# A change to a kernel

A Trainium2 kernel in raw Bass. Each change is traced through the code before it is run; then its result is given, and at the end why.

## The inputs

From the reference program:

~~~python
kernel_name = 'mk_gnn_preln_d2_gnn_r8_27dfb2'
~~~

The reference program's inputs, by name, type and shape:

~~~text
x: float32 [6250, 512]
src: int32 [100000]
dst: int32 [100000]
L0_gnn_W_src: float32 [512, 512]
L0_gnn_b_src: float32 [512]
L0_gnn_W_dst: float32 [512, 512]
L0_gnn_b_dst: float32 [512]
L0_gnn_W_val: float32 [512, 512]
L0_gnn_b_val: float32 [512]
L0_gnn_attn_l: float32 [8, 64]
L0_gnn_attn_r: float32 [8, 64]
L1_gnn_W1: float32 [512, 512]
L1_gnn_b1: float32 [512]
L1_gnn_W2: float32 [512, 512]
L1_gnn_b2: float32 [512]
~~~

## The kernel

This version passes the check below. Parts that the changes do not touch are left out, as marked.

~~~python
import numpy as np
import concourse.bass as bass
from concourse import mybir
from contextlib import ExitStack
F32 = mybir.dt.float32
BF16 = mybir.dt.bfloat16
F16 = mybir.dt.float16
I32 = mybir.dt.int32
ALU = mybir.AluOpType
ACT = mybir.ActivationFunctionType
AX = mybir.AxisListType
ds = bass.ds
P = 128
N, E, D, H = 6250, 100000, 512, 8
F = D // H
KC = D // P
TILES = -(-N // P)
NP = TILES * P
LAST = N - (TILES - 1) * P
J = -(-E // P)
EP = J * P
SLOTS = 8
BANKS = 4
HALF = D // 2 + H
AW = D + H
class Cut:
    def __init__(self, chunks):
        self.chunks = chunks
        self.edges = chunks * P
        self.groups = EP // self.edges
        self.slots = SLOTS // chunks
        unroll = 2 * self.slots
# ... lines 33 to 39 stand in the diff
XL = 8
OS = 8
# ... lines 42 to 48 stand in the diff
EL_BATCHES = 18
J0 = EL_BATCHES * EB
PCOLS = J - J0
# ... lines 52 to 54 left out
NA = -(-TILES // KT)
# ... lines 56 to 60 left out
class Step:
    def __init__(self, k, j, count, inner, turn=None):
        self.k, self.j, self.count, self.inner, self.turn = k, j, count, inner, turn
    def live(self, lag=0):
        return self.inner or 0 <= self.k - lag < self.count
    def past(self, n, lag=0):
        return self.inner or self.k - lag >= n
def pipelined(eng, count, unroll, lag, body, tail=0):
    lo = -(-(lag + unroll) // unroll) * unroll
    hi = lo + (count - tail - lo) // unroll * unroll
    for k in range(lo):
        body(Step(k, k % unroll, count, False, k // unroll))
    with eng.Fori(0, (hi - lo) // unroll) as i:
        for j in range(unroll):
            body(Step(i * unroll + (lo + j), j, count, True, i + lo // unroll))
    for k in range(hi, count + lag):
        body(Step(k, k % unroll, count, False, k // unroll))
def build(nc, x, src, dst, W_src, b_src, W_dst, b_dst, W_val, b_val, attn_l, attn_r, W1, b1, W2, b2, out):
    ctx = ExitStack()
    with ctx:
        def sb(name, shape, dt=F32):
            return ctx.enter_context(nc.sbuf_tensor(name, shape, dt))
        def ps(name, shape):
            return ctx.enter_context(nc.psum_tensor(name, shape, F32))
        def sem(name):
            return ctx.enter_context(nc.semaphore(name))
        def dram(name, shape, dt=F32):
            return nc.dram_tensor(name, shape, dt, kind="Internal").ap()
        src_rows = dram("src_rows", [GROUPS, GE], I32)
        dst_rows = dram("dst_rows", [GROUPS, GE], I32)
# ... lines 91 to 99 stand in the diff
        h2_tab = dram("h2_tab", [NP, D])
        h3_tab = dram("h3_tab", [NP, D])
        big = sb("big", [P, TILES * AW])
        edge = sb("edge", [P, 2 * J * H])
        rows_w = sb("rows_w", [P, SLOTS, AW])
# ... lines 105 to 115 left out
        gidx = [sb(f"gidx{c.chunks}", [P, c.blocks], I32) for c in (GAT, GCN)]
# ... lines 117 to 121 left out
        std = sb("std", [P, 2])
        rstd = sb("rstd", [P, 2])
        nmr = sb("nmr", [P, 2])
# ... lines 125 to 135 stand in the diff
        dinv = sb("dinv", [P, TILES])
        ind = sb("ind", [P, TILES])
        small = sb("small", [P, 8, TILES])
        er_idx = sb("er_idx", [P, TILES], I32)
        el_idx = sb("el_idx", [P, 2, EB], I32)
        el_rows = sb("el_rows", [P, 2, EB * H])
# ... lines 142 to 150 stand in the diff
        tail_st = sb("tail_st", [P, 2, H])
        carry = sb("carry", [P, H])
        el = edge[:, 0:J * H].rearrange("p (j h) -> p j h", h=H)
        top = edge[:, J * H:2 * J * H].rearrange("p (j h) -> p j h", h=H)
        w_step = edge[:, 0:SP * 2 * H].rearrange("p (w q) -> p w q", q=2 * H)
# ... lines 156 to 164 left out
        rows = rows_w[:, :, 0:D]
# ... lines 166 to 168 left out
        class Region:
            def __init__(self, ap):
                self.ap, self.at = ap, 0
            def __call__(self, n):
                self.at += n
                assert self.at <= self.ap.shape[1]
                return self.ap[:, self.at - n:self.at]
# ... lines 176 to 183 stand in the diff
        step_of = flat_rows[:, 0:GCN.blocks * P].bitcast(I32)
        g_from = [a.bitcast(BF16).rearrange("p (g n) -> p g n", n=c.blocks * P) for a, c in (
            (edge[:, 0:GAT.blocks ** 2 * P // 2], GAT),
            (flat_rows[:, GCN.blocks * P:GCN.blocks * P + GCN.blocks ** 2 * P // 2], GCN))]
# ... lines 188 to 213 left out
        halves = [slice(half * (J // 2), (half + 1) * (J // 2)) for half in range(2)]
        b_i = [part(c.blocks * 2 * c.edges).bitcast(I32).rearrange("p (b s e) -> p b s e", b=c.blocks, s=2)
# ... lines 216 to 221 left out
        def first(t):
            return big[:, ds(t * D, D)]
        mm = [ps("mm0", [P, D]), ps("mm1", [P, D])]
        tr = [ps("tr0", [P, D]), ps("tr1", [P, D])]
        sm = [ps("sm0", [P, D]), ps("sm1", [P, D])]
# ... lines 227 to 233 stand in the diff
        borders_in, bval_in = sem("borders_in"), sem("bval_in")
        dve_setup, folded = sem("dve_setup"), sem("folded")
        x_in = [sem(f"x_in{c}") for c in range(TILES // XL + 1)]
        stat_set, ln_set, std_set, h_set, h_turned, hT_set, eler_set = map(sem, (
            "stat_set", "ln_set", "std_set", "h_set", "h_turned", "hT_set", "eler_set"))
        el_kept, er_zeroed, wval_in, v_sum, v_set, step_of_set = map(sem, (
            "el_kept", "er_zeroed", "wval_in", "v_sum", "v_set", "step_of_set"))
        v_kept = [sem("v_kept0"), sem("v_kept1")]
        el_in = [sem("el_in0"), sem("el_in1")]
        srcdst_in = [sem("srcdst_in0"), sem("srcdst_in1")]
        er_scattered, er_in, w_kept, el_idx_set, sc_idx_set = map(sem, (
            "er_scattered", "er_in", "w_kept", "el_idx_set", "sc_idx_set"))
        el_placed = sem("el_placed")
        w_in = [sem(f"w_in{k}") for k in range(GAT.blocks)]
        dve_prep, pe_prep, hot_set, hot_used, std_deg, er_idx_set, w_exp = map(sem, (
            "dve_prep", "pe_prep", "hot_set", "hot_used", "std_deg", "er_idx_set", "w_exp"))
        w_turned, w_placed, e_set, big_zeroed = map(sem, ("w_turned", "w_placed", "e_set", "big_zeroed"))
# ... lines 251 to 270 stand in the diff
        x1_kept = [sem("x1_kept0"), sem("x1_kept1")]
        mids = []
        for n in ("gcn1", "gcn2"):
            mids.append(dict(
                w_in=sem(f"{n}_w_in"), y_set=sem(f"{n}_y_set"), h_set=sem(f"{n}_h_set"), turned=sem(f"{n}_turned"),
                hT_set=sem(f"{n}_hT_set"), summed=sem(f"{n}_summed"), tab_set=sem(f"{n}_tab_set"),
                seeded=sem(f"{n}_seeded"), kept=[sem(f"{n}_kept0"), sem(f"{n}_kept1")]))
        b_in = [sem("b1_in"), sem("b2_in")]
        y_set, out_set = sem("y_set"), sem("out_set")
        x1_in = x_in + [sem(f"x1_in{n}") for n in range(len(x_in), OS)]
        x1_before = [16] * len(x_in) + [0] * (OS - len(x_in))
        x1_early_in, out_kept = sem("x1_early_in"), sem("out_kept")
        def slot_total(t, par, per=16):
            return (t - par) * (per // 2) + per
        def all_kept(eng, pair, per=16):
# ... lines 286 to 288 left out
        def wait_alone(name, eng, which, value):
            eng.wait_ge(which, value)
            eng.sem_inc(waits_passed[name], 1)
# ... lines 292 to 294 left out
        prep, pe_steps = [0], [0]
        marks = {}
        @block.vector
        def _(dve):
            def did(ins):
                prep[0] += 1
                ins.then_inc(dve_prep, 1)
                dve.wait_ge(dve_prep, prep[0])
            def issue(ins):
                prep[0] += 1
                ins.then_inc(dve_prep, 1)
# ... lines 306 to 314 left out
            for n, c in enumerate((GAT, GCN)):
# ... lines 316 to 318 left out
                counted, summed = first_i.bitcast(F32), last_i.bitcast(F32)
                did(dve.memset(row[:, 0, :], 1e6))
                did(dve.memset(row[:, 1, :], 0.0))
                did(dve.tensor_scalar(first_i, first_i, 7, None, ALU.arith_shift_right))
                did(dve.tensor_scalar(last_i, last_i, 7, None, ALU.arith_shift_right))
                did(dve.tensor_copy(row[:, 1, 0:G], first_i))
                did(dve.tensor_copy(row[:, 0, 0:G], last_i))
# ... lines 326 to 334 stand in the diff
                marks[f"groups{n}"] = prep[0]
            dve.wait_ge(fold_in, 96)
            for s, w in enumerate((W_src_sb, W_dst_sb)):
                if s:
                    dve.wait_ge(folded, 5)
                dve.tensor_tensor(fold, w[:, :, :], attn_sb[:, s, :].unsqueeze(1).to_broadcast([P, KC, D]),
                                  ALU.mult).then_inc(dve_setup, 1)
                dve.tensor_tensor(bfold[:, s, :], bsd_sb[:, s, :], attn_sb[:, s, :], ALU.mult).then_inc(dve_setup, 1)
# ... lines 343 to 350 left out
            for n, c in enumerate((GAT, GCN)):
# ... lines 352 to 357 left out
                marks[f"from{n}"] = prep[0]
                turned()
                cols = stepcols[n][:, :, :]
# ... lines 361 to 371 stand in the diff
                marks[f"slots{n}"] = prep[0]
                turned()
                did(dve.memset(slot_i[n][0:1, 0:LAG], 0))
                for lo in range(0, c.blocks * P, D):
                    hi = min(lo + D, c.blocks * P)
# ... lines 377 to 464 left out
            def pick(s):
# ... lines 466 to 477 left out
                if s.live(2):
# ... lines 479 to 481 left out
                    dve.tensor_tensor(picked[:, par, :, :, :],
                                      sum_ps[(s.j - 2) % 4][:, 0:Q * NA * H].rearrange("p (q a h) -> p q a h", q=Q, h=H),
                                      a_hot[:, par, :, :].unsqueeze(3).to_broadcast([P, Q, NA, H]),
                                      ALU.mult).then_inc(el_masked, 1)
                if s.live(3):
                    g, par = s.k - 3, (s.j - 3) % 2
                    dve.wait_ge(el_masked, g + 1)
                    dve.tensor_reduce(edge[:, ds(g * (Q * H) + J0 * H, Q * H)].rearrange("p (q h) -> p q h", h=H),
                                      picked[:, par, :, :, :].rearrange("p q a h -> p q h a"), AX.X, ALU.add).then_inc(el_picked, 1)
            pipelined(dve, PCOLS // Q, 4, 3, pick)
            dve.wait_ge(el_picked, PCOLS // Q)
            blocks = [(n, c, b) for n, c in enumerate((GAT, GCN)) for b in range(c.blocks)]
# ... lines 494 to 509 stand in the diff
                    to_turn(i + 1)
                n_w = min(P, c.steps - b * P)
# ... lines 512 to 522 stand in the diff
            dve.wait_ge(borders_in, 32)
            did(dve.tensor_copy(edgecols[:, :], edgecols_i[:, :]))
            did(dve.tensor_tensor(cont[:, 1:J], dst_f[:, 1:J], dst_f[:, 0:J - 1], ALU.is_equal))
            did(dve.tensor_tensor(cont[:, 0:1], dst_f[:, 0:1], edgecols[:, 0:1], ALU.is_equal))
            did(dve.tensor_tensor(cont[:, J:J + 1], dst_f[:, J - 1:J], edgecols[:, 1:2], ALU.is_equal))
# ... lines 528 to 588 left out
            for b in range(GAT.blocks):
                n_w = min(P, SP - b * P)
                for q in range(4):
                    i = 4 * b + q
                    dve.wait_ge(w_turned, i + 1)
                    dve.tensor_copy(w_step[:, b * P:b * P + n_w, 4 * q:4 * q + 4],
                                    tr[i % 2][:, :].rearrange("p (q w) -> p w q", q=4)[:, 0:n_w, :]).then_inc(w_placed, 1)
            dve.wait_ge(w_placed, 4 * GAT.blocks)
# ... lines 597 to 608 stand in the diff
                    if s.j % BANKS == 0:
                        _, offs[0] = nc.values_load_multi_w_load_instructions(
# ... lines 611 to 617 stand in the diff
                        o = offs[0][s.j % BANKS]
                        if weighted:
                            for half, bank_ps in enumerate((sum_ps[bank], half_ps[bank])):
                                part = big[:, ds(o + half * (AW // 2), AW // 2)]
# ... lines 622 to 628 stand in the diff
                if s.live(lag):
                    t, par = s.k - lag, (s.j - lag) % 2
                    dve.wait_ge(m["turned"], t + 1)
                    if s.past(2, lag):
                        dve.wait_ge(m["summed"], t - 1)
                    dve.tensor_copy(rows[:, 4 + par, :], tr[par][:, :]).then_inc(m["hT_set"], 1)
            dve.wait_ge(bval_in, 16)
            dve.wait_ge(agg[0]["acc_added"], 2 * SP)
# ... lines 637 to 703 left out
        def _(sp):
# ... lines 705 to 715 left out
            def load_firsts(n, c):
                by_group = dst_line.rearrange("(g e) -> g e", e=c.edges)
# ... lines 718 to 730 left out
            dst_flat = dst_line.rearrange("(p j) -> p j", j=J)
            sp.dma_start(dst_i, dst_flat).then_inc(dst_in, 16)
            sp.wait_ge(pad_set, 4)
            for c in range(TILES // XL):
# ... lines 735 to 762 stand in the diff
            sp.wait_ge(dve_prep, marks["er_zero"])
            sp.dma_start(er_tab[0:EP, :].rearrange("(p j) h -> p (j h)", j=J),
                         er.rearrange("p j h -> p (j h)")).then_inc(er_zeroed, 16)
            sp.wait_ge(dve_prep, marks["low_T"])
# ... lines 767 to 775 left out
            sp.dma_start(er.rearrange("p j h -> p (j h)"),
                         er_tab[0:EP, :].rearrange("(p j) h -> p (j h)", j=J)).then_inc(er_in, 16)
            by_part = w_tab.rearrange("g n -> (g n)").rearrange("(p n) -> p n", p=P)
            for half, at in enumerate(halves):
                at = slice(at.start * H, at.stop * H)
# ... lines 781 to 790 stand in the diff
                    sp.wait_ge(m["tab_set"], t + 1)
                    sp.dma_start(tab[ds(t * P, P), :], rows[:, 6 + par, :]).then_inc(m["kept"][par], 16)
            def residual(s):
                t, par = s.k, s.j
                if s.live():
                    if s.past(2):
                        sp.wait_ge(x1_set, t - 1)
                    if s.inner or t < TILES - 1:
                        sp.dma_start(rows[:, par, :], x[ds(t * P, P), :]).then_inc(xr_in[par], 16)
                    else:
                        sp.dma_start(rows[0:LAST, par, :], x[t * P:N, :]).then_inc(xr_in[par], 16)
                if s.live(2):
                    t = s.k - 2
                    sp.wait_ge(x1_set, t + 1)
                    sp.dma_start(x1_tab[ds(t * P, P), :], acc(t)).then_inc(x1_kept[par], 16)
                keep_table(mids[0], h2_tab, s, 6)
            pipelined(sp, TILES, 2, 6, residual, tail=1)
            sp.wait_ge(xb_set, TILES)
            sp.dma_start(bias[:, :], on_all(b1)).then_inc(b_in[0], 16)
# ... lines 810 to 849 stand in the diff
            for slot in range(OS):
                load_x1(slot, slot)
            def keep_early(s):
                t = s.k
                sp.wait_ge(out_set, t + 1)
                sp.dma_start(out[ds(t * P, P), :], acc(t)).then_inc(out_kept, 16)
            pipelined(sp, EARLY_X1, OS, 0, keep_early)
            def keep_late(s):
                t = s.k + EARLY_X1
                sp.wait_ge(out_set, t + 1)
                if s.inner or t < TILES - 1:
                    sp.dma_start(out[ds(t * P, P), :], acc(t)).then_inc(out_kept, 16)
# ... lines 862 to 868 left out
        def _(pool):
# ... lines 870 to 889 left out
            pool.wait_ge(h_set, TILES)
            for n, c in enumerate((GAT, GCN)):
# ... lines 892 to 899 stand in the diff
            pool.wait_ge(el_kept, 16)
            pool.wait_ge(edges_in, 16)
            def batch(s):
                g, b = s.k, s.j
                if s.live():
                    pool.tensor_copy(el_idx[:, b, :], src_flat[:, ds(g * EB, EB)]).then_inc(el_idx_set, 1)
                    wait_alone("pool", pool, el_idx_set, g + 1)
                    for n in range(EB):
                        pool.indirect_dma_start(
                            el_rows[:, b, n * H:(n + 1) * H], None, el_tab,
                            bass.IndirectOffsetOnAxis(ap=el_idx[:, b, n:n + 1], axis=0)).then_inc(el_in[b], 16)
                if s.live(1):
                    g, b = s.k - 1, (s.j - 1) % 2
                    wait_alone("pool", pool, el_in[b], (g - b) * (8 * EB) + 16 * EB)
                    pool.tensor_copy(edge[:, ds(g * (EB * H), EB * H)], el_rows[:, b, :]).then_inc(el_placed, 1)
# ... lines 915 to 935 left out
            for at in halves:
                pool.tensor_tensor(el[:, at, :], el[:, at, :], er[:, at, :], ALU.add).then_inc(e_set, 1)
            pool.memset(big[:, scanned:], 0.0).then_inc(big_zeroed, 1)
            pool.wait_ge(w_kept, 32)
            for b in range(GAT.blocks):
                if b >= 2:
                    pool.wait_ge(w_turned, 4 * (b - 1))
                pool.indirect_dma_start(w_rows[:, b % 2, :], None, w_tab,
                                        bass.IndirectOffsetOnAxis(ap=gidx[0][:, b:b + 1], axis=0)).then_inc(w_in[b], 16)
            def gather(tab, a):
                c = a["cut"]
                per = IDX // c.chunks
                def step(s):
                    w, u, b = s.k, s.j % c.slots, s.j // per
# ... lines 950 to 956 stand in the diff
                        pool.indirect_dma_start(
# ... lines 958 to 974 stand in the diff
            def seed(m, s, lag):
                if s.live(lag):
                    t, par = s.k - lag, (s.j - lag) % 2
                    wait_alone("pool", pool, m["tab_set"], t + 1)
                    pool.tensor_tensor(acc(t), rows[:, 6 + par, :], rows[:, 6 + par, :], ALU.add).then_inc(m["seeded"], 1)
            def residual(s):
                if s.live():
                    t, par = s.k, s.j
                    wait_alone("pool", pool, xr_scaled, t + 1)
                    wait_alone("pool", pool, xb_set, t + 1)
                    pool.tensor_tensor(acc(t), acc(t), rows[:, par, :], ALU.add).then_inc(x1_set, 1)
                if s.live(5):
                    t, par = s.k - 5, (s.j - 5) % 2
                    wait_alone("pool", pool, x1_kept[par], slot_total(t, par))
                seed(mids[0], s, 5)
# ... lines 990 to 1003 stand in the diff
            act.wait_ge(ln_set, 7)
            act.activation(ln[:, 3, :], ln[:, 1, :], ACT.Sqrt, bias=epsc[:, 0:1]).then_inc(std_set, 1)
            act.wait_ge(ln_set, 9)
            def first_layer(s):
                if s.live():
# ... lines 1009 to 1011 left out
                    act.activation(rows[:, 2 + par, :], first(t), ACT.Relu,
                                   bias=ln[:, 1, ds(t, 1)], scale=ln[:, 2, ds(t, 1)]).then_inc(h_set, 1)
                if s.live(2):
# ... lines 1015 to 1018 left out
                    act.activation(rows[:, par, 0:HALF], mm[par][:, 0:HALF], ACT.Copy).then_inc(v_set, 1)
                    act.activation(rows[:, par, HALF:D], sm[par][:, 0:D - HALF], ACT.Copy).then_inc(v_set, 1)
            pipelined(act, TILES, 2, 2, first_layer)
            act.wait_ge(dve_prep, marks["hist"])
            act.activation(small[:, 6, :], hist[:, :], ACT.Sqrt, bias=twoc[:, 0:1]).then_inc(std_deg, 1)
# ... lines 1024 to 1029 stand in the diff
                    n = s.k
                    if s.past(1):
                        act.wait_ge(a["onehot_set"], n)
                    for c in range(2):
                        act.activation(dist[:, c, :], iota[:, :], ACT.Abs,
                                       bias=a["ndrel"][:, ds(n * 2 + c, 1)]).then_inc(a["dist_set"], 1)
                    act.wait_ge(a["dist_set"], 2 * n + 2)
                    if s.past(2):
# ... lines 1038 to 1045 stand in the diff
                    t, par = s.k - lag, (s.j - lag) % 2
                    act.wait_ge(m["summed"], t + 1)
                    if s.past(2, lag):
                        act.wait_ge(m["seeded"], t - 1)
                        act.wait_ge(m["kept"][par], slot_total(t - 2, par))
                    act.activation(rows[:, 6 + par, :], mm[par][:, :], ACT.Copy).then_inc(m["tab_set"], 1)
# ... lines 1052 to 1078 left out
        def _(pe):
            pe.wait_ge(ident_set, 2)
            pe.wait_ge(dve_prep, marks["groups1"])
            for n, c in enumerate((GAT, GCN)):
                for v in range(2):
                    for g in range(c.blocks):
                        last = pe.matmul(sm[0][:, v * c.blocks + g:v * c.blocks + g + 1], g_row[n][:, v, g * P:(g + 1) * P],
# ... lines 1086 to 1088 left out
                for b in range(c.blocks):
                    for g in range(c.blocks):
                        last = pe.matmul(sm[1][:, 2 * b:2 * b + 2], g_from[n][:, g, b * P:(b + 1) * P], g_val[n][:, g, :],
# ... lines 1092 to 1094 left out
                for b in range(c.blocks):
                    last = pe.matmul(mm[b // BANKS][0:1, b % BANKS * P:(b % BANKS + 1) * P],
# ... lines 1097 to 1101 left out
            def turn(bank, slot, done):
                for k in range(KC):
                    last = nc.tensor.transpose(bank[:, k * P:(k + 1) * P], rows[:, slot, k * P:(k + 1) * P], ident[:, :])
                last.then_inc(done, 1)
            def product(bank, slot, rhs, done):
                for k in range(KC):
                    last = nc.tensor.matmul(bank, rows[:, slot, k * P:(k + 1) * P], rhs(k), start=(k == 0), stop=(k == KC - 1))
                last.then_inc(done, 1)
            def first_layer(s):
# ... lines 1111 to 1116 left out
                if s.live(1):
# ... lines 1118 to 1122 left out
                    for k in range(KC):
                        for half, bank in enumerate((mm[par], sm[par])):
                            last = pe.matmul(bank[:, 0:HALF], rows[:, 4 + par, k * P:(k + 1) * P],
                                             wmat[:, k, half * HALF:(half + 1) * HALF], start=(k == 0), stop=(k == KC - 1))
                    last.then_inc(v_sum, 1)
                if s.inner or s.k < HB:
                    b, par = s.k, s.j
                    pe.wait_ge(hot_set, 2 * b + 2)
                    for j in range(JB):
                        last = pe.matmul(hist_ps[:, 0:TILES], hot_low[:, par, j, :], hot_blk[:, par, j, :],
# ... lines 1133 to 1140 left out
            for b in range(PB):
                last = pe.transpose((misc, hist_ps)[b // 4][:, b % 4 * P:(b % 4 + 1) * P], low_f[:, b * P:(b + 1) * P], ident[:, :])
            last.then_inc(pe_prep, 1)
            def pick(s):
                g, par, bank = s.k, s.j % 2, s.j
# ... lines 1146 to 1148 left out
                for q in range(Q):
                    for kt in range(KT):
                        for part in range(3):
                            last = pe.matmul(sum_ps[bank][:, q * NA * H:(q + 1) * NA * H],
# ... lines 1153 to 1157 left out
            for c in (GAT, GCN):
                for b in range(c.blocks):
                    pe.wait_ge(dve_prep, marks[f"block{i}"])
                    for s in range(2):
                        for h in range(c.chunks):
                            last = pe.transpose(tr[i % 2][:, (c.chunks * s + h) * P:(c.chunks * s + h + 1) * P],
# ... lines 1164 to 1166 left out
            for n in range(3):
                pe.wait_ge(dve_prep, marks["ends"][n])
                for i in range(2):
                    last = pe.transpose(misc[0:H, i * P:(i + 1) * P], tail_st[:, i, :], ident[:, :])
                last.then_inc(pe_prep, 1)
                pe.wait_ge(dve_prep, marks["carried"][n])
                lo = 1 if n == 2 else 0
                pe.transpose(sm[1][:, 0:H], carry_row[:, 2, lo:lo + P], ident[0:H, 0:H]).then_inc(pe_prep, 1)
            for b in range(GAT.blocks):
                pe.wait_ge(w_in[b], 16)
                halves = w_rows[:, b % 2, :].rearrange("p (c e h) -> p c h e", c=2, h=H)
                for q in range(4):
                    i = 4 * b + q
                    if i >= 2:
                        pe.wait_ge(w_placed, i - 1)
                    for n in range(4):
                        c, h = divmod(4 * q + n, H)
                        last = pe.transpose(tr[i % 2][:, n * P:(n + 1) * P], halves[:, c, h, :], ident[:, :])
# ... lines 1185 to 1220 stand in the diff
                pe.wait_ge(m["w_in"], 16)
                def step(s):
                    if s.live(lag):
                        t, par = s.k - lag, (s.j - lag) % 2
                        pe.wait_ge(m["h_set"], t + 1)
                        if s.past(2, lag):
                            pe.wait_ge(m["hT_set"], t - 1)
                        turn(tr[par], 2 + par, m["turned"])
                    if s.live(lag + 1):
                        t, par = s.k - lag - 1, (s.j - lag - 1) % 2
                        pe.wait_ge(m["hT_set"], t + 1)
                        if s.past(2, lag + 1):
                            pe.wait_ge(m["tab_set"], t - 1)
# ... lines 1234 to 1240 stand in the diff
_INS = ["x", "src", "dst", "L0_gnn_W_src", "L0_gnn_b_src", "L0_gnn_W_dst", "L0_gnn_b_dst", "L0_gnn_W_val", "L0_gnn_b_val",
        "L0_gnn_attn_l", "L0_gnn_attn_r", "L1_gnn_W1", "L1_gnn_b1", "L1_gnn_W2", "L1_gnn_b2"]
def kernel(**inputs):
# ... lines 1244 to 1254 left out
~~~

## The check

Each version is built for the chip and then run in the instruction-level simulator with its race detector on. The run must end, and the outputs must be finite and agree with the reference within bounds. A version can fail by a data race, a semaphore race, a deadlock, NaN or inf, wrong values, a read of memory that it has not written, or a refusal by the build. The simulator fills memory that was never written with NaN and refuses most reads of bytes that still belong to an earlier tile.

## Change 1, to the kernel above

~~~diff
--- before.py
+++ after.py
@@ -33,7 +33,6 @@
         self.steps = -(-(self.groups + TILES - 1) // unroll) * unroll
         self.blocks = -(-self.steps // P)
 GAT, GCN = Cut(2), Cut(1)
-GPAD = -(-GCN.groups // 16) * 16
 GE = GAT.edges
 GROUPS = GAT.groups
 SP = GAT.steps
@@ -42,7 +41,8 @@
 EARLY_X1 = 2 * J * H // D // XL * XL
 IDX = 16
 LAG = 2
-FREED = 2
+PAIRS = 3
+WB = 12
 JB = 17
 HB = J // JB
 EB = 13
@@ -91,9 +91,6 @@
         el_tab = dram("el_tab", [NP, H])
         er_tab = dram("er_tab", [EP + NP, H])
         w_tab = dram("w_tab", [GROUPS, GE * H])
-        ends_tab = dram("ends_tab", [1, GCN.groups], I32)
-        need_tab = dram("need_tab", [GCN.blocks, P], I32)
-        slot_tab = dram("slot_tab", [GCN.blocks, P], I32)
         low_tab = dram("low_tab", [PB * P, P], F16)
         v_tab = dram("v_tab", [NP, D])
         x1_tab = dram("x1_tab", [NP, D])
@@ -125,11 +122,8 @@
         epsc = sb("epsc", [P, 1])
         twoc = sb("twoc", [P, 1])
         eler_hots = sb("eler_hots", [P, TILES * 2 * H])
-        src_flat = sb("src_flat", [P, GCN.steps], I32)
-        need_i = sb("need_i", [P, GCN.blocks], I32)
-        slotcol_i = sb("slotcol_i", [P, GCN.blocks], I32)
-        src_step = sb("src_step", [P, GAT.steps * 2], I32)
-        src_group = sb("src_group", [P, GPAD], I32)
+        src_flat = sb("src_flat", [P, J], I32)
+        src_step = [sb(f"src_step{c.chunks}", [P, c.steps * c.chunks], I32) for c in (GAT, GCN)]
         ndrel = [sb(f"ndrel{c.chunks}", [P, c.steps * c.chunks]) for c in (GAT, GCN)]
         slot_i = [sb(f"slot_i{c.chunks}", [1, 8 + c.blocks * P], I32) for c in (GAT, GCN)]
         hist = sb("hist", [P, TILES])
@@ -142,9 +136,6 @@
         sc_rows = sb("sc_rows", [P, SB, H])
         sc_idx = sb("sc_idx", [P, SB], I32)
         row_idx = sb("row_idx", [P, 2, IDX], I32)
-        need_row = ndrel[0][0:1, 0:GCN.steps].bitcast(I32)
-        ends_row = src_step[0:1, 0:GCN.groups]
-        slot_row = src_flat[0:1, 0:GCN.steps]
         edgecols_i = sb("edgecols_i", [P, 2], I32)
         edgecols = sb("edgecols", [P, 2])
         stepcols = [sb(f"stepcols{c.chunks}", [P, 6, c.blocks]) for c in (GAT, GCN)]
@@ -176,8 +167,8 @@
         part = Region(edge[:, :])
         fold = part(KC * D).rearrange("p (k n) -> p k n", k=KC)
         bfold = part(2 * D).rearrange("p (s n) -> p s n", s=2)
-        g_i = [[src_group[0:1, 0:GAT.groups], src_group[0:1, GAT.groups:2 * GAT.groups]],
-               [src_step[0:1, 0:GCN.groups], ndrel[0][0:1, 0:GCN.groups].bitcast(I32)]]
+        g_i = [[src_step[1][0:1, 0:GAT.groups], src_step[1][0:1, GAT.groups:2 * GAT.groups]],
+               [src_step[0][0:1, 0:GCN.groups], ndrel[0][0:1, 0:GCN.groups].bitcast(I32)]]
         g_row = [part(2 * c.blocks * P)[0:1, :].rearrange("p (s g) -> p s g", s=2) for c in (GAT, GCN)]
         assert part.at <= J * H
         flat_rows = rows_w[:, :, :].rearrange("p s n -> p (s n)")
@@ -227,7 +218,7 @@
         hist_ps = ps("hist_ps", [P, D])
         misc = ps("misc", [P, D])
         sum_ps, half_ps = mm + tr, sm + [hist_ps, misc]
-        ends_kept, tabs_kept, tabs_in, chunks_in = map(sem, ("ends_kept", "tabs_kept", "tabs_in", "chunks_in"))
+        w_ps = [bank[:, 0:WB * 2 * H].rearrange("p (w q) -> p w q", q=2 * H) for bank in (sum_ps[3], half_ps[3])]
         pad_set, const_set, ident_set, edges_kept, fold_in, edges_in, dst_in = map(sem, (
             "pad_set", "const_set", "ident_set", "edges_kept", "fold_in", "edges_in", "dst_in"))
         firsts_in = [sem("firsts_in0"), sem("firsts_in1")]
@@ -251,20 +242,14 @@
         low_kept, src_hot_set, el_summed, a_hot_set, el_masked, el_picked = map(sem, (
             "low_kept", "src_hot_set", "el_summed", "a_hot_set", "el_masked", "el_picked"))
         low_in = [sem(f"low_in{b}") for b in range(4)]
-        gcn_rows_in = [sem(f"gcn_rows_in{u}") for u in range(SLOTS)]
-        gcn_idx_in = [sem("gcn_idx_in0"), sem("gcn_idx_in1")]
         agg = []
         for n, c in (("gat", 0), ("gcn1", 1), ("gcn2", 1)):
-            by_group = dict(rows_in=[sem(f"{n}_rows_in{u}") for u in range(GAT.slots)]) if c == 0 else dict(
-                rows_ready=sem(f"{n}_rows_ready"), slot_free=sem(f"{n}_slot_free"), rows_in=gcn_rows_in, idx_in=gcn_idx_in,
-                rows_before=[16 * (n == "gcn2") * len(range(u, GCN.groups, SLOTS)) for u in range(SLOTS)],
-                idx_before=[16 * (n == "gcn2") * len(range(b * IDX, GCN.groups, 2 * IDX)) for b in range(2)])
             agg.append(dict(
-                by_group,
-                cut=(GAT, GCN)[c], ndrel=ndrel[c], slot=slot_i[c],
+                cut=(GAT, GCN)[c], src=src_step[c], ndrel=ndrel[c], slot=slot_i[c],
+                rows_in=[sem(f"{n}_rows_in{u}") for u in range((GAT, GCN)[c].slots)],
                 idx_set=sem(f"{n}_idx_set"), dist_set=sem(f"{n}_dist_set"), onehot_set=sem(f"{n}_onehot_set"),
                 msg_set=sem(f"{n}_msg_set"), step_sum=sem(f"{n}_step_sum"), acc_added=sem(f"{n}_acc_added")))
-        xb_set = sem("xb_set")
+        xb_set, w_ps_set = sem("xb_set"), sem("w_ps_set")
         rden_set, xr_scaled, x1_set, x1_stat, x1_var, x1_std, x1_rstd, x1_nmr = map(sem, (
             "rden_set", "xr_scaled", "x1_set", "x1_stat", "x1_var", "x1_std", "x1_rstd", "x1_nmr"))
         xr_in = [sem("xr_in0"), sem("xr_in1")]
@@ -326,9 +311,6 @@
                 did(dve.scalar_tensor_tensor(counted, row[:, 0, 0:G], 1.0, row[:, 1, 0:G], ALU.add, ALU.subtract))
                 did(dve.tensor_tensor_scan(summed, ones[0:1, 0:1].to_broadcast([1, G]), counted, 0.0, ALU.mult, ALU.add))
                 did(dve.tensor_tensor(row[:, 0, 0:G], summed, counted, ALU.subtract))
-                if n == 1:
-                    did(dve.tensor_copy(first_i, summed))
-                    marks["ends_row"] = prep[0]
                 did(dve.tensor_tensor(summed, row[:, 1, 0:G], row[:, 0, 0:G], ALU.subtract))
                 did(dve.tensor_copy(row[:, 1, 0:1], summed[:, 0:1]))
                 did(dve.tensor_tensor(row[:, 1, 1:G], summed[:, 1:G], summed[:, 0:G - 1], ALU.subtract))
@@ -361,11 +343,6 @@
                 did(dve.tensor_copy(cols[:, 0:2, :], sm[1][:, 0:2 * c.blocks].rearrange("p (b v) -> p v b", v=2)))
                 did(dve.tensor_scalar(gidx[n][:, :], cols[:, 0, :], -1.0, None, ALU.add))
                 marks[f"gidx{n}"] = prep[0]
-                if n == 1:
-                    did(dve.tensor_copy(need_i[:, :], cols[:, 0, :]))
-                    did(dve.tensor_scalar(slotcol_i[:, :], gidx[n][:, :], SLOTS - 1, None, ALU.bitwise_and))
-                    did(dve.tensor_scalar(slotcol_i[:, :], slotcol_i[:, :], float(AW), None, ALU.mult))
-                    marks["slotcol"] = prep[0]
                 did(dve.tensor_tensor(cols[:, 4, :], cols[:, 1, :], stepf[:, 0:c.blocks], ALU.add))
                 did(dve.tensor_scalar(tile0[n][:, :], cols[:, 4, :], float(P), None, ALU.mult))
                 did(dve.tensor_scalar(cols[:, 5, :], cols[:, 4, :], float(TILES - 1), float(AW), ALU.min, ALU.mult))
@@ -494,16 +471,12 @@
             def to_turn(i):
                 n, c, b = blocks[i]
                 if b == 0:
-                    if n == 1:
-                        dve.wait_ge(chunks_in, 32)
-                    dve.wait_ge(srcdst_in[n], 16 * (2 - n) * c.blocks)
+                    dve.wait_ge(srcdst_in[n], 16 * 2 * c.blocks)
                 half = b_f[:, i % 2, :, 0:c.edges]
                 issue(dve.tensor_copy(half[:, 0, :], b_i[n][:, b, 0, :]))
                 issue(dve.tensor_scalar(half[:, 1, :], b_i[n][:, b, 1, :], tile0[n][:, b:b + 1], -1.0,
                                         ALU.subtract, ALU.mult))
                 marks[f"block{i}"] = prep[0]
-            dve.wait_ge(ends_kept, 16)
-            issue(dve.memset(src_group[:, GCN.groups:GPAD], 0))
             to_turn(0)
             for i, (n, c, b) in enumerate(blocks):
                 if i + 1 < len(blocks):
@@ -512,11 +485,7 @@
                 turned()
                 got = tr[i % 2][:, 0:2 * c.edges].rearrange("p (s c w) -> p s w c", s=2, c=c.chunks)
                 at = slice(b * P * c.chunks, (b * P + n_w) * c.chunks)
-                if n == 0:
-                    issue(dve.tensor_copy(src_step[:, at].rearrange("p (w c) -> p w c", c=c.chunks), got[:, 0, 0:n_w, :]))
-                else:
-                    n_g = min(P, c.groups - b * P)
-                    issue(dve.tensor_copy(src_group[:, b * P:b * P + n_g], tr[i % 2][:, 0:n_g]))
+                issue(dve.tensor_copy(src_step[n][:, at].rearrange("p (w c) -> p w c", c=c.chunks), got[:, 0, 0:n_w, :]))
                 issue(dve.tensor_copy(ndrel[n][:, at].rearrange("p (w c) -> p w c", c=c.chunks), got[:, 1, 0:n_w, :]))
             settle()
             marks["tables"] = prep[0]
@@ -597,12 +566,15 @@
             def aggregate(a, weighted):
                 per = 2 if weighted else 1
                 c, offs = a["cut"], [None]
+                banks = PAIRS if weighted else BANKS
                 def step(s):
                     if weighted and s.live():
                         w, u = s.k, s.j % c.slots
                         dve.wait_ge(a["rows_in"][u], (w - u) * 8 + 32)
                         view = rows[:, 2 * u:2 * u + 2, :].rearrange("p c (h f) -> p c h f", f=F)
-                        weights = w_step[:, w, :].rearrange("p (c h) -> p c h", c=2)
+                        weights = w_ps[s.j // WB][:, s.j % WB, :].rearrange("p (c h) -> p c h", c=2)
+                        if s.j % WB == 0:
+                            dve.wait_ge(w_ps_set, s.turn * 2 + (s.j // WB + 1))
                         dve.tensor_tensor(view, view, weights.unsqueeze(3).to_broadcast([P, 2, H, F]),
                                           ALU.mult).then_inc(a["msg_set"], 1)
                         dve.tensor_copy(rows_w[:, 2 * u:2 * u + 2, D:AW], weights).then_inc(a["msg_set"], 1)
@@ -611,7 +583,7 @@
                             a["slot"][0:1, ds(s.k, BANKS)], engines=(mybir.EngineType.DVE,), min_val=0,
                             max_val=(TILES - 1) * AW, skip_runtime_bounds_check_because="clamped when the table is made")
                     if s.live(LAG):
-                        w, bank = s.k - LAG, (s.j - LAG) % BANKS
+                        w, bank = s.k - LAG, (s.j - LAG) % banks
                         dve.wait_ge(a["step_sum"], w + 1)
                         if s.past(1, LAG):
                             dve.wait_ge(a["acc_added"], per * w)
@@ -622,7 +594,7 @@
                                 dve.tensor_tensor(part, part, bank_ps[:, 0:AW // 2], ALU.add).then_inc(a["acc_added"], 1)
                         else:
                             dve.tensor_tensor(big[:, ds(o, D)], big[:, ds(o, D)], sum_ps[bank][:, :], ALU.add).then_inc(a["acc_added"], 1)
-                pipelined(dve, c.steps, 2 * BANKS, LAG, step)
+                pipelined(dve, c.steps, 2 * WB if weighted else 2 * BANKS, LAG, step)
             dve.wait_ge(big_zeroed, 1)
             aggregate(agg[0], True)
             def bank_out(m, s, lag):
@@ -735,28 +707,17 @@
                 sp.dma_start(big[:, c * XL * D:(c + 1) * XL * D].rearrange("p (t d) -> p t d", d=D),
                              x[c * XL * P:(c + 1) * XL * P, :].rearrange("(t p) d -> p t d", p=P)).then_inc(x_in[c], 16)
             sp.dma_start(first(TILES - 1)[0:LAST, :], x[(TILES - 1) * P:N, :]).then_inc(x_in[TILES // XL], 16)
-            sp.dma_start(src_flat[:, 0:J], src_rows.rearrange("g e -> (g e)").rearrange("(p j) -> p j", j=J)).then_inc(edges_in, 16)
+            sp.dma_start(src_flat[:, :], src_rows.rearrange("g e -> (g e)").rearrange("(p j) -> p j", j=J)).then_inc(edges_in, 16)
             sp.wait_ge(folded, 10)
             sp.dma_start(wmat[:, :, 0:D], W_val.rearrange("(k p) n -> p k n", p=P)).then_inc(wval_in, 16)
             with nc.allow_non_contiguous_dma(reason="single dst at the borders of partitions"):
                 sp.dma_start(edgecols_i[1:P, 0:1], dst_flat[0:P - 1, J - 1:J]).then_inc(borders_in, 16)
                 sp.dma_start(edgecols_i[0:P - 1, 1:2], dst_flat[1:P, 0:1]).then_inc(borders_in, 16)
-                sp.wait_ge(dve_prep, marks["ends_row"])
-                sp.dma_start(ends_tab, ends_row).then_inc(ends_kept, 16)
-                sp.wait_ge(dve_prep, marks["slotcol"])
-                sp.dma_start(need_tab.rearrange("b p -> p b"), need_i[:, :]).then_inc(tabs_kept, 16)
-                sp.dma_start(slot_tab.rearrange("b p -> p b"), slotcol_i[:, :]).then_inc(tabs_kept, 16)
             def keep_v(s):
                 t, par = s.k, s.j
                 sp.wait_ge(v_set, 2 * t + 2)
                 sp.dma_start(v_tab[ds(t * P, P), :], rows[:, par, :]).then_inc(v_kept[par], 16)
             pipelined(sp, TILES, 2, 0, keep_v)
-            sp.wait_ge(h_set, TILES)
-            src_chunks = src_rows.rearrange("g (c e) -> (g c) e", e=P)
-            whole = GCN.groups // P
-            sp.dma_start(b_i[1][:, 0:whole, 0, :], src_chunks[0:whole * P, :].rearrange(
-                "(b p) e -> p b e", p=P)).then_inc(chunks_in, 16)
-            sp.dma_start(b_i[1][0:GCN.groups - whole * P, whole, 0, :], src_chunks[whole * P:, :]).then_inc(chunks_in, 16)
             sp.wait_ge(eler_set, TILES)
             sp.dma_start(el_tab.rearrange("(t p) h -> p t h", p=P), eler[:, :, 0:H]).then_inc(el_kept, 16)
             sp.dma_start(wmat[:, :, 0:D], W1.rearrange("(k p) n -> p k n", p=P)).then_inc(mids[0]["w_in"], 16)
@@ -781,10 +742,6 @@
                 sp.wait_ge(w_exp, half + 1)
                 sp.dma_start(by_part[:, at], edge[:, at]).then_inc(w_kept, 16)
             sp.wait_ge(rden_set, 2)
-            sp.wait_ge(tabs_kept, 32)
-            sp.dma_start(ends_row, ends_tab).then_inc(tabs_in, 16)
-            for row, tab in ((need_row, need_tab), (slot_row, slot_tab)):
-                sp.dma_start(row, tab.rearrange("b p -> (b p)")[0:GCN.steps].rearrange("(a n) -> a n", a=1)).then_inc(tabs_in, 16)
             def keep_table(m, tab, s, lag):
                 if s.live(lag):
                     t, par = s.k - lag, (s.j - lag) % 2
@@ -810,40 +767,16 @@
             sp.wait_ge(mids[0]["summed"], TILES)
             sp.dma_start(wmat[:, :, 0:D], W2.rearrange("(k p) n -> p k n", p=P)).then_inc(mids[1]["w_in"], 16)
             all_kept(sp, x1_kept)
-            def load_idx(a, at, b):
-                sp.dma_start(row_idx[:, b, :], src_group[:, ds(at, IDX)]).then_inc(a["idx_in"][b], 16)
-            def relay(a, early):
-                c, free = a["cut"], [None]
-                def step(s):
-                    g, u = s.k, s.j % SLOTS
-                    sp.wait_ge(a["rows_in"][u], (g - u) * 2 + (16 + a["rows_before"][u]))
-                    sp.sem_inc(a["rows_ready"], 1)
-                    if s.j % IDX == 0 and (s.inner or g + IDX < c.groups):
-                        load_idx(a, g + IDX, (s.j // IDX + 1) % 2)
-                    if s.j % 4 == 0:
-                        lo = FREED if not s.inner and g == 0 else 0
-                        n = 4 if s.inner else min(4, c.groups - g)
-                        _, ends = nc.values_load_multi_w_load_instructions(
-                            ends_row[:, ds(g + lo - FREED, n - lo)], engines=(mybir.EngineType.SP,), min_val=1,
-                            max_val=c.steps)
-                        free[0] = (None,) * lo + tuple(ends)
-                    if s.past(FREED):
-                        sp.wait_ge(a["step_sum"], free[0][s.j % 4])
-                        sp.sem_inc(a["slot_free"], 1)
-                    if early and s.j == 2 * IDX - 1:
-                        sp.dma_start(edge[:, ds(s.turn * D, D)], x1_tab[ds(s.turn * P, P), :]).then_inc(x1_early_in, 16)
-                assert not early or EARLY_X1 == c.groups // (2 * IDX)
-                pipelined(sp, c.groups, 2 * IDX, 0, step)
-            sp.wait_ge(tabs_in, 48)
-            load_idx(agg[1], 0, 0)
-            relay(agg[1], True)
+            def fetch_early(s):
+                sp.wait_ge(agg[1]["acc_added"], s.k * 32 + 32)
+                sp.dma_start(edge[:, ds(s.k * D, D)], x1_tab[ds(s.k * P, P), :]).then_inc(x1_early_in, 16)
+            assert 32 * EARLY_X1 <= GCN.steps
+            pipelined(sp, EARLY_X1, 2, 0, fetch_early)
             def between(s):
                 keep_table(mids[1], h3_tab, s, 0)
             pipelined(sp, TILES, 2, 0, between)
             sp.wait_ge(mids[1]["y_set"], TILES)
             sp.dma_start(bias[:, :], on_all(b2)).then_inc(b_in[1], 16)
-            load_idx(agg[2], 0, 0)
-            relay(agg[2], False)
             sp.wait_ge(agg[2]["acc_added"], GCN.steps)
             def load_x1(k, slot):
                 sp.dma_start(rows[:, slot, :], x1_tab[ds((k + EARLY_X1) * P, P), :]).then_inc(x1_in[slot], 16)
@@ -892,8 +825,6 @@
                 pool.wait_ge(dve_prep, marks[f"gidx{n}"])
                 for b in range(c.blocks):
                     for s, tab in enumerate((src_rows, dst_rows)):
-                        if n == 1 and s == 0:
-                            continue
                         by_group = tab if c.chunks == 2 else tab.rearrange("g (c e) -> (g c) e", e=c.edges)
                         pool.indirect_dma_start(b_i[n][:, b, s, :], None, by_group,
                                                 bass.IndirectOffsetOnAxis(ap=gidx[n][:, b:b + 1], axis=0)).then_inc(srcdst_in[n], 16)
@@ -950,7 +881,7 @@
                     if s.past(c.slots):
                         wait_alone("pool", pool, a["step_sum"], w - c.slots + 1)
                     if s.j % per == 0:
-                        pool.tensor_copy(row_idx[:, b, :], src_step[:, ds(w * c.chunks, IDX)]).then_inc(a["idx_set"], 1)
+                        pool.tensor_copy(row_idx[:, b, :], a["src"][:, ds(w * c.chunks, IDX)]).then_inc(a["idx_set"], 1)
                         wait_alone("pool", pool, a["idx_set"], s.turn * 2 + (b + 1))
                     for i in range(c.chunks):
                         slot, n = u * c.chunks + i, (s.j % per) * c.chunks + i
@@ -958,17 +889,6 @@
                             rows[:, slot, :], None, tab,
                             bass.IndirectOffsetOnAxis(ap=row_idx[:, b, n:n + 1], axis=0)).then_inc(a["rows_in"][u], 16)
                 pipelined(pool, c.steps, 2 * per, 0, step)
-            def gather_groups(tab, a):
-                def step(s):
-                    g, u, b = s.k, s.j % SLOTS, s.j // IDX
-                    if s.past(SLOTS):
-                        wait_alone("pool", pool, a["slot_free"], g - SLOTS + 1)
-                    if s.j % IDX == 0:
-                        wait_alone("pool", pool, a["idx_in"][b], s.turn * 16 + (16 + a["idx_before"][b]))
-                    pool.indirect_dma_start(
-                        rows[:, u, :], None, tab,
-                        bass.IndirectOffsetOnAxis(ap=row_idx[:, b, s.j % IDX:s.j % IDX + 1], axis=0)).then_inc(a["rows_in"][u], 16)
-                pipelined(pool, a["cut"].groups, 2 * IDX, 0, step)
             pool.wait_ge(dve_prep, marks["tables"])
             all_kept(pool, v_kept)
             gather(v_tab, agg[0])
@@ -990,14 +910,12 @@
             pipelined(pool, TILES, 2, 5, residual)
             all_kept(pool, mids[0]["kept"])
             all_kept(pool, x1_kept)
-            pool.wait_ge(mids[0]["seeded"], TILES)
-            gather_groups(h2_tab, agg[1])
+            gather(h2_tab, agg[1])
             def between(s):
                 seed(mids[1], s, 3)
             pipelined(pool, TILES, 2, 3, between)
             all_kept(pool, mids[1]["kept"])
-            pool.wait_ge(mids[1]["seeded"], TILES)
-            gather_groups(h3_tab, agg[2])
+            gather(h3_tab, agg[2])
         @block.scalar
         def _(act):
             act.wait_ge(const_set, 9)
@@ -1024,6 +942,10 @@
             for half, at in enumerate(halves):
                 act.wait_ge(dve_prep, marks[f"arg{half}"])
                 act.activation(el[:, at, :], el[:, at, :], ACT.Exp).then_inc(w_exp, 1)
+            def weights_out(n, b):
+                at = ds(n * WB, WB) if isinstance(n, int) and n * WB + WB <= SP or not isinstance(n, int) else slice(n * WB, SP)
+                n_w = WB if not isinstance(n, int) else min(WB, SP - n * WB)
+                act.activation(w_ps[b][:, 0:n_w, :], w_step[:, at, :], ACT.Copy).then_inc(w_ps_set, 1)
             def make_onehots(a):
                 per = 2 // a["cut"].chunks
                 def pair(s):
@@ -1038,8 +960,18 @@
                         act.wait_ge(a["step_sum"], per * (n - 1))
                     act.activation(onehot[:, s.j % 2, :, :], dist[:, :, :], ACT.Relu,
                                    bias=ones[:, 0:1], scale=-1.0).then_inc(a["onehot_set"], 1)
-                pipelined(act, a["cut"].steps // per, 4, 0, pair)
+                    if per == 1 and s.j % WB == 2:
+                        half = s.j // WB
+                        batch = s.turn * 2 + (half + 1)
+                        if s.inner or batch * WB < SP:
+                            weights_out(batch, (half + 1) % 2)
+                if per == 1:
+                    pipelined(act, SP, 2 * WB, 0, pair, tail=2 * WB)
+                else:
+                    pipelined(act, a["cut"].steps // per, 4, 0, pair)
             act.wait_ge(dve_prep, marks["tables"])
+            act.wait_ge(w_placed, 4 * GAT.blocks)
+            weights_out(0, 0)
             make_onehots(agg[0])
             def table_out(m, s, lag):
                 if s.live(lag):
@@ -1185,36 +1117,26 @@
                     last.then_inc(w_turned, 1)
             def aggregate(a, weighted):
                 c = a["cut"]
-                per = 2 if weighted else 1
-                need, slot = [None], [None]
+                per, banks = (2, PAIRS) if weighted else (1, BANKS)
                 def step(s):
-                    w, u, bank = s.k, s.j % c.slots, s.j % BANKS
-                    if not weighted and s.j % BANKS == 0:
-                        _, need[0] = nc.values_load_multi_w_load_instructions(
-                            need_row[:, ds(w, BANKS)], engines=(mybir.EngineType.PE,), min_val=1, max_val=c.groups)
-                        _, slot[0] = nc.values_load_multi_w_load_instructions(
-                            slot_row[:, ds(w, BANKS)], engines=(mybir.EngineType.PE,), min_val=0, max_val=(SLOTS - 1) * AW,
-                            skip_runtime_bounds_check_because="masked when the table is made")
+                    w, u, bank = s.k, s.j % c.slots, s.j % banks
                     if weighted:
                         pe.wait_ge(a["onehot_set"], w + 1)
                         pe.wait_ge(a["msg_set"], 2 * w + 2)
                         hots = [onehot[:, s.j % 2, n, :] for n in range(2)]
                     else:
                         pe.wait_ge(a["onehot_set"], s.turn * (c.slots // 2) + (s.j // 2 + 1))
-                        pe.wait_ge(a["rows_ready"], need[0][bank])
+                        pe.wait_ge(a["rows_in"][u], (w - u) * 2 + 16)
                         hots = [onehot[:, s.j // 2 % 2, s.j % 2, :]]
-                    if s.past(BANKS):
-                        pe.wait_ge(a["acc_added"], per * (w - BANKS + 1))
-                    if weighted:
-                        halves = ((sum_ps[bank], 0, AW // 2), (half_ps[bank], AW // 2, AW))
-                        for n, hot in enumerate(hots):
-                            for bank_ps, lo, hi in halves:
-                                last = pe.matmul(bank_ps[:, 0:hi - lo], hot, rows_w[:, c.chunks * u + n, lo:hi],
-                                                 start=(n == 0), stop=(n == c.chunks - 1))
-                    else:
-                        last = pe.matmul(sum_ps[bank][:, :], hots[0], flat_rows[:, ds(slot[0][bank], D)], start=True, stop=True)
+                    if s.past(banks):
+                        pe.wait_ge(a["acc_added"], per * (w - banks + 1))
+                    halves = ((sum_ps[bank], 0, AW // 2), (half_ps[bank], AW // 2, AW)) if weighted else ((sum_ps[bank], 0, D),)
+                    for n, hot in enumerate(hots):
+                        for bank_ps, lo, hi in halves:
+                            last = pe.matmul(bank_ps[:, 0:hi - lo], hot, rows_w[:, c.chunks * u + n, lo:hi],
+                                             start=(n == 0), stop=(n == c.chunks - 1))
                     last.then_inc(a["step_sum"], 1)
-                pipelined(pe, c.steps, 8, 0, step)
+                pipelined(pe, c.steps, 4 * PAIRS if weighted else 8, 0, step)
             pe.wait_ge(w_placed, 4 * GAT.blocks)
             aggregate(agg[0], True)
             def dense_layer(m, lag):
@@ -1234,7 +1156,6 @@
                         product(mm[par][:, :], 4 + par, lambda k: wmat[:, k, 0:D], m["summed"])
                 pipelined(pe, TILES, 2, lag + 1, step)
             dense_layer(mids[0], 0)
-            pe.wait_ge(tabs_in, 48)
             aggregate(agg[1], False)
             dense_layer(mids[1], 0)
             aggregate(agg[2], False)
~~~

### Trace

Step 1. Hunks in order.
- Constants: GPAD and FREED go; PAIRS=3 and WB=12 come.
- DRAM ends_tab, need_tab, slot_tab go.
- SBUF: src_flat becomes [P,J]; need_i, slotcol_i, src_group go; src_step becomes a list of two.
- need_row, ends_row, slot_row go. g_i moves to src_step[1], src_step[0], ndrel[0].
- w_ps: views of 192 columns in sum_ps[3] (tr1) and half_ps[3] (misc).
- Semaphores: relay ones go, rows_in is per aggregate, w_ps_set is new.
- DVE: ends and slotcol work goes, src_step[1] is filled from tr, weights are read from w_ps, 3 banks, unroll 24.
- SP: relay, table DMAs and chunk loads go; fetch_early comes.
- Pool: src_rows gather for n=1 returns; gather() serves the GCN; two `seeded` waits go.
- ACT: weights_out. PE: 3 banks weighted, direct rows_in wait for the GCN.

Step 2. Numbers. TILES=49, J=782. GAT: 391 groups, 4 slots, 440 steps, 4 blocks. GCN: 782 groups, 8 slots, 832 steps, 7 blocks. AW=520. SBUF words: src_flat -50, need_i and slotcol_i -14, src_group -784, second src_step +832: a net decrease of 16 words. Semaphores: the aggregate dicts had 4 + 8 + 2 + 4 for rows and relay, plus 4 global ones = 22; now 20 rows_in plus w_ps_set = 21. Space and semaphore counts do not grow.

Step 3. Scratch overlap. g_i[0] takes src_step[1][0:1, 0:782] of 832 columns; g_i[1] takes 782 of 880 in src_step[0] and ndrel[0]. Is a table written over them too early? The DVE works through them with `did(...)`, and the table writes come later on the same engine. The removed `ends_kept` wait guarded a DMA reading ends_row, and that DMA is gone.

Step 4. GCN source table. Pool issues 2 gathers for each of 7 blocks: 14*16=224, and the DVE waits `16 * 2 * c.blocks` = 224. The src_rows view [782,128] has the shape of the dst_rows view already gathered with the same gidx[1]. The removed SP chunk load waited for h_set; Pool has `pool.wait_ge(h_set, TILES)` before this loop. For the last block n_w=832-768=64 and `got[:, 0, 0:n_w, :]` is [P,64,1], so src_step[1] columns 0..831 are all written. `settle()` and marks["tables"] precede Pool's reads.

Step 5. DVE weighted loop: lag 2, unroll 24. lo=48, hi=48+392//24*24=432, tail 432..441. At k=0 it waits w_ps_set>=1; k=12: 2; k=48: turn 2, so 5; k=420: 17*2+2=36; k=432: 37. Bank `(s.j - LAG) % 3`: at j=0 it gives 1, and (24-2)%3=1. Offsets reload at j%4==0, and 24 is a multiple of 4. The load at k=440 reads columns 440..443 of 520. The slot u=j%4 holds as well.

Step 6. ACT loop: count 440, unroll 24, tail 24. lo=24, hi=24+384=408. Batch 0 is emitted before the loop. k=2 emits batch 1 into bank 1; k=14 batch 2 into bank 0; last inner k=398 emits batch 34 (columns 408..419); k=410 batch 35 (420..431); k=422 batch 36, where 444>440 selects slice(432,440) with n_w=8; k=434 gives 444<440 false. That is 37 increments, exactly the DVE's last demand.

Step 7. Can ACT overwrite weights still being read? At k=12m+2 it writes over batch m-1, steps up to 12m-1. It has waited `step_sum >= n - 1` = 12m+1, so PE finished step 12m, which waited `msg_set >= 2*w+2`, counting both DVE reads of the weights. For m=1: k=14, step_sum 13, steps 0..12 done, batch 0 ends at 11. Closed with a step of margin.

Step 8. Do ACT and the DVE meet in one bank? Batch b is read in one bank while b+1 goes to the other; the Trainium skill's PSUM page makes collisions a matter of bank × quadrant, and each [P,512] fp32 tensor fills a bank. PE uses indices 0..2 only (mm0, mm1, tr0, sm0, sm1, hist_ps). Earlier use of tr1 ends with w_placed=16, and `act.wait_ge(w_placed, 4 * GAT.blocks)` comes first; misc was read by the DVE earlier in its stream. PE's later turns into tr[1] follow msg_set 880.

Step 9. Operands. The DVE multiply has one PSUM input and one SBUF input; the copy reads PSUM into SBUF. ACT writes fp32 to PSUM. w_step is filled for columns 0..439 and all 16 q values.

Step 10. PE weighted: unroll 12, divisible by 3, 4 and 2. At w=3 it waits acc_added>=2, step 0 drained from bank 0. Cycle? PE w needs DVE message w and accumulation w-3, made in DVE step w-1. DVE step 12m+12 needs ACT pair 12m+2, which needs PE step 12m. Pool w needs PE w-4. No edge points forwards in step number, and every wait on `step_sum` points to an earlier step, so there is no cycle.

Step 11. PE GCN: slot u waits `(w - u) * 2 + 16`: w=0: 16; w=8: 32; w=831: 824*2+16=1664=104*16. Each aggregate has fresh semaphores, so zero bases are right. onehot_set: turn*4 + j//2+1, one per two steps.

Step 12. Pool GCN gather: 832=26*32. Step w waits step_sum w-7 before reusing the slot. row_idx[b] is rewritten 32 steps after its first use, after step w-8 was summed. The last copy reads 816..831.

Step 13. The dropped `seeded` waits. Can a gather into slots 6 or 7 overtake the last Pool seed, or PE and the DVE overtake acc(t) writes? gather() begins with a Pool tensor_copy into row_idx and waits for its idx_set. That instruction follows every seed in Pool's queue; a Q7 core starts the next instruction only after its share of the previous one, so completion on all eight cores covers the seeds. DMAs issue after that wait, and rows_in, step_sum and the DVE's add follow. The removed gather_groups had no such copy, which accounts for its explicit wait. This relies on the detector carrying Pool order through idx_set.

Step 14. fetch_early: 24 trips waiting 32..768, at most 832. It writes edge columns up to 12288 of 12512. The last w_step reader, ACT batch 36, precedes any agg[1] accumulation through w_ps_set and the DVE's stream. x1_tab is complete after `all_kept(sp, x1_kept)`. SP's lost h_set wait is covered by v_set in keep_v before it writes el_tab and W1. No other engine waits on SP during agg[1].

Step 15. DVE register pressure: the weighted aggregate makes 12+6+3 slot loads against 7 before, each of four values. Loads of the same kind already exceed one group's registers many times over, and no printed line keeps old groups live. The Trainium skill does not say how many exist.

Step 16. Weighing. No printed line yields a fault. The riskiest new access is ACT's write over w_ps, closed by the step_sum wait; next is Pool's gather after the seeds, closed by the idx_set wait. Unseen lines and register allocation remain as residual risk. A pass is forecast.

Verdict before the run: it passes the check (chance of passing: 84 in 100).

### Result

The version passed the check. It also gave the right result on a Trainium2 chip.

## Why change 1 passed

A near version failed with a data race:

~~~text
PsumBankConflict: PSUM bank conflict (core 0): DVE READ(sm0) and the earlier Activation WRITE(sm0) both use PSUM bank 4, partitions 0-31, and nothing orders them: the earlier instruction is Activation instruction #165 and engine DVE is only synchronized with Activation instructions through #157.
Prior Instruction I-5647 : ACT Activation out=[dt.float32@sm0_set+264:[[512, 128], [1, 16]]] in=[dt.float32@edge_set+64:[[12512, 128], [1, 16]], 0, 1, 0] func=ActivationFunctionType.Copy  update:S[w_ps_set]++1
[cut]
~~~

From that version to this one (the hunks that bear on the fault; 2 others are left out):

~~~diff
--- before.py
+++ after.py
@@ -42,5 +42,6 @@
 IDX = 16
 LAG = 2
-AHEAD = 2
+PAIRS = 3
+WB = 12
 JB = 17
 HB = J // JB
@@ -218,5 +219,5 @@
         misc = ps("misc", [P, D])
         sum_ps, half_ps = mm + tr, sm + [hist_ps, misc]
-        w_ps = [bank[:, AW // 2 + 4:AW // 2 + 4 + 2 * H] for bank in half_ps]
+        w_ps = [bank[:, 0:WB * 2 * H].rearrange("p (w q) -> p w q", q=2 * H) for bank in (sum_ps[3], half_ps[3])]
         pad_set, const_set, ident_set, edges_kept, fold_in, edges_in, dst_in = map(sem, (
             "pad_set", "const_set", "ident_set", "edges_kept", "fold_in", "edges_in", "dst_in"))
@@ -566,4 +567,5 @@
                 per = 2 if weighted else 1
                 c, offs = a["cut"], [None]
+                banks = PAIRS if weighted else BANKS
                 def step(s):
                     if weighted and s.live():
@@ -571,6 +573,7 @@
                         dve.wait_ge(a["rows_in"][u], (w - u) * 8 + 32)
                         view = rows[:, 2 * u:2 * u + 2, :].rearrange("p c (h f) -> p c h f", f=F)
-                        weights = w_ps[s.j % BANKS].rearrange("p (c h) -> p c h", c=2)
-                        dve.wait_ge(w_ps_set, w + 1)
+                        weights = w_ps[s.j // WB][:, s.j % WB, :].rearrange("p (c h) -> p c h", c=2)
+                        if s.j % WB == 0:
+                            dve.wait_ge(w_ps_set, s.turn * 2 + (s.j // WB + 1))
                         dve.tensor_tensor(view, view, weights.unsqueeze(3).to_broadcast([P, 2, H, F]),
                                           ALU.mult).then_inc(a["msg_set"], 1)
@@ -581,5 +584,5 @@
                             max_val=(TILES - 1) * AW, skip_runtime_bounds_check_because="clamped when the table is made")
                     if s.live(LAG):
-                        w, bank = s.k - LAG, (s.j - LAG) % BANKS
+                        w, bank = s.k - LAG, (s.j - LAG) % banks
                         dve.wait_ge(a["step_sum"], w + 1)
                         if s.past(1, LAG):
@@ -940,6 +943,8 @@
                 act.wait_ge(dve_prep, marks[f"arg{half}"])
                 act.activation(el[:, at, :], el[:, at, :], ACT.Exp).then_inc(w_exp, 1)
-            def weights_out(w, bank):
-                act.activation(w_ps[bank], w_step[:, w, :], ACT.Copy).then_inc(w_ps_set, 1)
+            def weights_out(n, b):
+                at = ds(n * WB, WB) if isinstance(n, int) and n * WB + WB <= SP or not isinstance(n, int) else slice(n * WB, SP)
+                n_w = WB if not isinstance(n, int) else min(WB, SP - n * WB)
+                act.activation(w_ps[b][:, 0:n_w, :], w_step[:, at, :], ACT.Copy).then_inc(w_ps_set, 1)
             def make_onehots(a):
                 per = 2 // a["cut"].chunks
@@ -956,11 +961,16 @@
                     act.activation(onehot[:, s.j % 2, :, :], dist[:, :, :], ACT.Relu,
                                    bias=ones[:, 0:1], scale=-1.0).then_inc(a["onehot_set"], 1)
-                    if per == 1 and (s.inner or n + AHEAD < a["cut"].steps):
-                        weights_out(n + AHEAD, (s.j + AHEAD) % BANKS)
-                pipelined(act, a["cut"].steps // per, 4, 0, pair, tail=AHEAD if per == 1 else 0)
+                    if per == 1 and s.j % WB == 2:
+                        half = s.j // WB
+                        batch = s.turn * 2 + (half + 1)
+                        if s.inner or batch * WB < SP:
+                            weights_out(batch, (half + 1) % 2)
+                if per == 1:
+                    pipelined(act, SP, 2 * WB, 0, pair, tail=2 * WB)
+                else:
+                    pipelined(act, a["cut"].steps // per, 4, 0, pair)
             act.wait_ge(dve_prep, marks["tables"])
             act.wait_ge(w_placed, 4 * GAT.blocks)
-            for w in range(AHEAD):
-                weights_out(w, w)
+            weights_out(0, 0)
             make_onehots(agg[0])
             def table_out(m, s, lag):
@@ -1108,7 +1118,7 @@
             def aggregate(a, weighted):
                 c = a["cut"]
-                per = 2 if weighted else 1
+                per, banks = (2, PAIRS) if weighted else (1, BANKS)
                 def step(s):
-                    w, u, bank = s.k, s.j % c.slots, s.j % BANKS
+                    w, u, bank = s.k, s.j % c.slots, s.j % banks
                     if weighted:
                         pe.wait_ge(a["onehot_set"], w + 1)
@@ -1119,6 +1129,6 @@
                         pe.wait_ge(a["rows_in"][u], (w - u) * 2 + 16)
                         hots = [onehot[:, s.j // 2 % 2, s.j % 2, :]]
-                    if s.past(BANKS):
-                        pe.wait_ge(a["acc_added"], per * (w - BANKS + 1))
+                    if s.past(banks):
+                        pe.wait_ge(a["acc_added"], per * (w - banks + 1))
                     halves = ((sum_ps[bank], 0, AW // 2), (half_ps[bank], AW // 2, AW)) if weighted else ((sum_ps[bank], 0, D),)
                     for n, hot in enumerate(hots):
~~~

The riskiest new accesses are ACT's copies of weights into PSUM during aggregation. The skill's PSUM page sets the rule: two engines must not use one bank × quadrant at once, even at disjoint columns.

In the near version `w_ps` was `bank[:, AW // 2 + 4:AW // 2 + 4 + 2 * H]` inside every `half_ps` bank. At pair k ACT had waited `step_sum` k-1, then wrote the weights of step k+2 into bank (k+2) % 4. That is the bank of step k-2, which the DVE may be draining at that moment. The message shows ACT's write at `sm0_set+264` and a DVE read of `sm0`, with the DVE synchronized only through ACT #157, not #165. The read is likely that drain; the message does not print the instruction.

Here the sums rotate over `PAIRS = 3` banks, and the weights sit alone in `sum_ps[3]` and `half_ps[3]`. While the DVE reads one batch, ACT fills the other bank. At pair 12m+2 ACT overwrites batch m-1 after `step_sum` 12m+1; PE step 12m had waited `msg_set` 24m+2, so every weight read through step 12m was done. `w_ps_set` orders the new batch before its reads.

The trace in hindsight. The forecast was right. Steps 7 and 8 decided it: the `step_sum` chain protects the old batch, and the dedicated banks keep ACT's writes away from the DVE's drains, the conflict seen in the near version. The recounts hold: 37 increments of `w_ps_set`, 21 semaphores against 22, 16 words fewer of SBUF, 21 slot loads against 7, and 1664 at w=831. Step 15 rested on a guess about registers; the pass settles that this build accepts it. Step 13 left open whether the order through `idx_set` is accepted in place of the `seeded` waits; the simulator pass settles that for the checker, and the chip run gave the right result.

To carry over. When a kernel parks operands in spare PSUM columns, check each write against every other engine's use of that whole bank × quadrant, including the drain of an older step. Then count the waits that order reuse of a batch.
